# A change to a kernel

A Trainium2 kernel in raw Bass. Each change is traced through the code before it is run; then its result is given, and at the end why.

## The inputs

From the reference program:

~~~python
kernel_name = 'mk_decoder_postln_d1_seqx_r4_6bf86f'
~~~

The reference program's inputs, by name, type and shape:

~~~text
x: float32 [16, 100, 512]
ctx_512: float32 [16, 361, 128]
L0_attn_Wq: float32 [512, 512]
L0_attn_bq: float32 [512]
L0_attn_Wk: float32 [128, 512]
L0_attn_bk: float32 [128]
L0_attn_Wv: float32 [128, 512]
L0_attn_bv: float32 [128]
L0_attn_Wo: float32 [512, 512]
L0_attn_bo: float32 [512]
L0_xattn_Wq: float32 [512, 512]
L0_xattn_Wkv_expand: float32 [1024, 128]
L0_xattn_Wout: float32 [512, 512]
L0_ffn_gate_w: float32 [8, 512]
L0_ffn_expert_w: float32 [8, 512, 512]
L0_ffn_expert_b: float32 [8, 512]
~~~

## The kernel

This version passes the check below. Parts that the changes do not touch are left out, as marked.

~~~python
from contextlib import ExitStack
import concourse.bass as bass
from concourse import mybir
F32 = mybir.dt.float32
F32R = mybir.dt.float32r
U32 = mybir.dt.uint32
ALU = mybir.AluOpType
ACT = mybir.ActivationFunctionType
AX_X = mybir.AxisListType.X
B, T, D, P = 16, 100, 512, 128
KC = D // P
HQ, HKV, HD = 32, 8, 16
J = HQ // HKV
XH, XD = 16, 32
XC = 4
KVW = HKV * HD
QKW = D + KVW
QKVW = D + 2 * KVW
E = 8
EPS = 1e-5
SELF_SCALE = HD ** -0.5
CROSS_SCALE = XD ** -0.5
VPITCH = P + HD
XRECIPS = 6
GB = 4
NG = B // GB
GT = GB * T
LO = 32
def build_decoder(nc, x, xT, ctxT, w_qkv, b_qkv, w_o, b_o, w_xkv, w_xq, w_xo, w_gate, w_exp, b_exp,
                  rope_cos, rope_sin, ident_c, select_c, causal_c, causal_t_c, expert_ids_c, out):
    with ExitStack() as ctx:
        def sb(name, shape, dt=F32, stack=ctx):
            return stack.enter_context(nc.sbuf_tensor(name, shape, dt))
        def sem(name):
            return ctx.enter_context(nc.semaphore(name))
# ... lines 36 to 118 left out
        moe_zeroed = sem("moe_zeroed")
        gate_loaded = sem("gate_loaded")
        ids_loaded = sem("ids_loaded")
        eb_loaded = sem("eb_loaded")
# ... lines 123 to 125 left out
        t2_even = sem("t2_even")
        t2_odd = sem("t2_odd")
        gate_done = sem("gate_done")
        logits_ready = sem("logits_ready")
        top_ready = sem("top_ready")
        top_index = sem("top_index")
        top_step = sem("top_step")
# ... lines 133 to 141 left out
        xg_split = sem("xg_split")
        xg_used = sem("xg_used")
        y_done = sem("y_done")
        summed_t = sem("summed_t")
        yt_done = sem("yt_done")
        ew_high = sem("ew_high")
        ew_split = sem("ew_split")
        fin_stats = sem("fin_stats")
        fin_mom = sem("fin_mom")
        fin_eps = sem("fin_eps")
        fin_rstd = sem("fin_rstd")
        fin_ready = sem("fin_ready")
        qkv_loaded = [sem(f"qkv_loaded{k}") for k in range(4)]
        w_loaded = {n: sem(f"w_loaded_{n}") for n in ("o", "xkv", "xq", "xo")}
        ew_loaded = [sem(f"ew_loaded{e}") for e in range(E)]
        fin_free = [sem(f"fin_free{i}") for i in range(GB)]
        banks = ctx.enter_context(nc.psum_tensor("banks", [P, 8, 512], F32))
        PJ = [banks[:, 0, :], banks[:, 1, :]]
        PT = [banks[:, 2, :], banks[:, 3, :]]
        PU = [banks[:, 4, :], banks[:, 5, :]]
        PO = [banks[:, 6, :], banks[:, 7, :]]
        TB = [banks[:, i, :] for i in (2, 3, 0, 1)]
        PY = [banks[:, 4 + i, :] for i in range(KC)]
        with ExitStack() as same_place:
            def room(name, shape, dt=F32):
                return sb(name, shape, dt, same_place)
            gT = room("gT", [P, NG, GT], F32R)
            gT_hi, gT_lo = gT[0:E], gT[LO:LO + E]
            sumT = room("sumT", [P, KC, GT])
            eb_in = sumT[0:E].rearrange("e c n -> e (c n)")[:, 0:D]
            eb_hi = room("eb_hi", [P, D], F32R)
            eb_lo = room("eb_lo", [P, D], F32R)
            spread = room("spread", [P, E], F32R)
            pick = room("pick", [T, 2, B, E])
            fin = room("fin", [T, GB, D])
            with ExitStack() as same_again:
                xg_in1 = sb("xg_in1", [P, KC, GB, T], F32, same_again)
            xg_lo1 = room("xg_lo1", [P, KC, GB, T], F32R)
        x2_full = sb("x2", [P, B, D])
        x2 = x2_full[0:T]
        w_landing = x2_full[:].rearrange("p b d -> p (b d)")
        ident = sb("ident", [P, P])
        ident_r = sb("ident_r", [P, P], F32R)
        minus_half = sb("minus_half", [T, 1])
        eps_col = sb("eps_col", [T, 1])
        def three_passes(out, a_hi, a_lo, b_hi, b_lo, first=True, last=True):
            nc.tensor.matmul(out, a_hi, b_hi, start=first, stop=False)
            nc.tensor.matmul(out, a_hi, b_lo, start=False, stop=False)
            return nc.tensor.matmul(out, a_lo, b_hi, start=False, stop=last)
        with ExitStack() as attn:
            def asb(name, shape, dt=F32):
                return sb(name, shape, dt, attn)
            weights = [("qkv", w_qkv, KC, QKVW), ("o", w_o, KC, D), ("xkv", w_xkv, 1, 2 * D),
                       ("xq", w_xq, KC, D), ("xo", w_xo, KC, D)]
            w_order = {name: i for i, (name, *_) in enumerate(weights[1:])}
# ... lines 197 to 258 left out
            def chunked(src):
                return src.rearrange("(c p) n -> p c n", p=P)
            def pipeline(eng, step):
                for it in range(3):
                    step(it, True, it >= 1, it >= 2, True)
                with eng.Fori(3, B - 1) as it:
                    step(it, True, True, True, True)
                step(B - 1, True, True, True, False)
                step(B, False, True, True, False)
                step(B + 1, False, False, True, False)
            with nc.Block() as block:
                @block.sync
                def _(sp):
                    def load_weight(n, src):
                        sp.dma_start(landing[n], chunked(src)).then_inc(w_loaded[n], 16)
                    def load_xT(b):
                        sp.wait_ge(x_split, b)
                        sp.dma_start(xT_in[:], xT.rearrange("(c p) (b t) -> b p c t", p=P, t=T)[b])\
                          .then_inc(xT_loaded, 16)
                    def load_xin(b):
                        sp.wait_ge(xres_ready, b)
                        sp.dma_start(xin[:], x[b]).then_inc(xin_loaded, 16)
                    def load_ctx(b):
                        sp.wait_ge(c_split, b)
                        sp.dma_start(cT_in[:], ctxT.rearrange("p (b t) -> b p t", t=T)[b])\
                          .then_inc(ctx_loaded, 16)
                    load_xT(0)
                    for k in range(KC):
                        sp.dma_start(landing["qkv"][:, k], chunked(w_qkv)[:, k]).then_inc(qkv_loaded[k], 16)
                    for dst, src in ((ident, ident_c), (bias_qkv, b_qkv), (cos_t, rope_cos), (sin_t, rope_sin),
                                     (bias_o, b_o), (select_in, select_c), (causal_in, causal_c), (causal_t_in, causal_t_c)):
                        sp.dma_start(dst[:], src).then_inc(const_loaded, 16)
# ... lines 291 to 296 left out
                    def step(it, self_, cross, outp, more):
                        if more:
                            load_xT(it + 1)
                            load_xin(it + 1)
                            load_ctx(it + 1)
                    pipeline(sp, step)
                @block.scalar
                def _(act):
                    def copy(dst, src):
                        return nc.scalar.activation(dst, src, ACT.Copy)
                    def split_weight(n):
                        act.wait_ge(w_loaded[n], 16)
                        copy(w_hi[n][:], landing[n]).then_inc(w_high, 1)
                    def split_x(b):
                        act.wait_ge(xT_loaded, 16 * b + 16)
                        act.wait_ge(kv_done, b)
                        copy(xT_hi[:], xT_in[:]).then_inc(x_high, 1)
                    def copy_kT(b):
                        act.wait_ge(kt_done, b + 1)
                        for strip in range(4):
                            rows = slice(32 * strip, 32 * strip + 32)
                            copy(kT[rows, :, :, strip, :], PO[0][rows, 0:4 * T].rearrange("p (s h t) -> p s h t", s=2, h=2))\
                                .then_inc(kt_read, 1)
                    def high_qk(b):
                        act.wait_ge(roped, b + 1)
                        copy(q_parts[:, :, 0, :], qk[:, 0:D].rearrange("t (h d) -> t h d", d=HD))\
                            .then_inc(q_high, 1)
                        for dup in range(2):
                            copy(k_parts[:, 0, :, dup, :], qk[:, D:QKW].rearrange("t (h d) -> t h d", d=HD))\
                                .then_inc(k_high, 1)
# ... lines 327 to 330 left out
                    act.wait_ge(const_loaded, 16 * 8)
                    copy(ident_r[:], ident[:]).then_inc(const_ready, 1)
                    copy(select[:], select_in[:]).then_inc(const_ready, 1)
                    copy(causal[:], causal_in).then_inc(const_ready, 1)
# ... lines 335 to 338 left out
                    def step(it, self_, cross, outp, more):
                        b, c, y = it, it - 1, it - 2
                        if self_:
                            for n in range(2):
                                act.wait_ge(qt_done, 2 * b + n + 1)
                                copy(qT[:, n], PJ[n][:, 0:4 * T]).then_inc(qt_read, 1)
                        if cross:
                            act.wait_ge(x1t_done, c + 1)
# ... lines 347 to 349 left out
                            act.wait_ge(xv_done, c + 1)
                            copy(xv_wide[:, :, 0:XD], PJ[1][0:T, :].rearrange("t (h d) -> t h d", d=XD))\
                                .then_inc(xv_copied, 1)
                        if self_:
                            act.wait_ge(ctx_loaded, 16 * b + 16)
                            copy(cT_hi[:], cT_in[:]).then_inc(c_high, 1)
                        if isinstance(it, int) and it == 0:
                            for n in ("o", "xkv", "xq"):
                                split_weight(n)
                        if more:
                            split_x(b + 1)
                        if cross:
                            act.wait_ge(xq_done, c + 1)
                            copy(xq_tok[:], PJ[0][0:T, :]).then_inc(xq_copied, 1)
                        if outp:
                            act.wait_ge(cross_norm, 4 * y + 4)
                            copy(oxT_hi[:], oxT[:]).then_inc(oxt_high, 1)
                        if cross:
                            act.wait_ge(xqt_done, c + 1)
                            for strip in range(4):
                                rows = slice(32 * strip, 32 * strip + 32)
                                copy(xqT_hi[rows, :, strip, :], PJ[1][rows, 0:XC * T].rearrange("p (c t) -> p c t", c=XC))\
                                    .then_inc(xqt_high, 1)
                            act.wait_ge(xkt_done, c + 1)
# ... lines 374 to 390 left out
                        if cross:
                            act.wait_ge(mxt_done, c + 1)
                            copy(xmaxT[:], PJ[1][:, 0:XC * T]).then_inc(mxt_read, 1)
                        if isinstance(it, int) and it == 1:
                            split_weight("xo")
                        for i in range(XC):
# ... lines 397 to 401 left out
                            if cross:
                                act.wait_ge(stx_done, 4 * c + i + 1)
                                if self_:
                                    act.wait_ge(pv_done, 8 * b + 4 + i + 1)
                                else:
                                    act.wait_ge(pvx_done, 4 * c + i - 3)
                                nc.scalar.activation(probs[:, i], PU[i % 2][0:T, 0:XC * T], ACT.Exp,
# ... lines 409 to 414 left out
                    def split_x(b):
                        pool.wait_ge(x_high, b + 1)
                        nc.gpsimd.tensor_tensor(xT_lo[:], xT_in[:], xT_hi[:].bitcast(F32), ALU.subtract)\
                            .then_inc(x_split, 1)
# ... lines 419 to 479 left out
                def _(dve):
                    v = nc.vector
                    def low_part(dst, src, hi):
                        return v.tensor_tensor(dst, src, hi.bitcast(F32), ALU.subtract)
                    def split_weight(n):
                        dve.wait_ge(w_high, w_order[n] + 1)
                        low_part(w_lo[n][:], landing[n], w_hi[n][:]).then_inc(w_ready, 1)
# ... lines 487 to 514 left out
                    def low_q(b):
                        dve.wait_ge(q_high, b + 1)
                        low_part(q_parts[:, :, 1, :], qk[:, 0:D].rearrange("t (h d) -> t h d", d=HD),
                                 q_parts[:, :, 0, :]).then_inc(q_split, 1)
                    def cross_reciprocals(half, first, last):
                        cols = slice(first * T, last * T)
                        v.reciprocal(xrecip[:, cols], PT[half][:, cols]).then_inc(xrecip_done, 1)
                    def cross_normalise(i):
                        at = 64 * (i % 2)
                        v.tensor_tensor(oxT[XD * i:XD * i + XD, :], PT[i // 2][at:at + XD, 0:XC * T],
                                        xrecip[at + XD:at + 2 * XD, :], ALU.mult).then_inc(cross_norm, 1)
                    rotate(0, False)
                    low_q(0)
                    def step(it, self_, cross, outp, more):
# ... lines 529 to 555 left out
                        if cross:
                            for strip in range(4):
                                rows = slice(32 * strip, 32 * strip + 32)
                                dve.wait_ge(xqt_high, 4 * c + strip + 1)
                                low_part(xqT_lo[rows, :, strip, :], PJ[1][rows, 0:XC * T].rearrange("p (c t) -> p c t", c=XC),
                                         xqT_hi[rows, :, strip, :]).then_inc(xqt_split, 1)
                            dve.wait_ge(xkt_high, c + 1)
                            low_part(xkT_lo[:], PO[0][:, 0:XC * T].rearrange("p (c t) -> p c t", c=XC), xkT_hi[:])\
                                .then_inc(xkt_split, 1)
                        if outp:
                            dve.wait_ge(wxo_done, y + 1)
                            dve.wait_ge(x1_kept, y + 1)
                            v.tensor_tensor(summed_y[:], PT[0][0:T, :], x1_old[:], ALU.add).then_inc(yres_added, 1)
                            dve.wait_ge(yres_added, y + 1)
                            v.bn_stats(ystats[:], summed_y[:]).then_inc(ystats_done, 1)
                            dve.wait_ge(const_ready, 12)
                            dve.wait_ge(ystats_done, y + 1)
                            v.bn_aggr(ymoments[:], ystats[:]).then_inc(ymom_done, 1)
                        for i in range(XC):
                            if cross:
                                dve.wait_ge(sx_done, 4 * c + i + 1)
                                bank = (PJ[0], PT[1])[i % 2]
                                v.reduce_max(xrow_max[:, i].rearrange("q (h r) -> q h r", h=XC)[:, :, 2], bank[0:T, 0:XC * T].rearrange("q (c k) -> q c k", c=XC),
                                             AX_X).then_inc(sx_max, 1)
                            if i == 1 and outp:
# ... lines 581 to 583 left out
                        if self_:
                            for half in range(2):
# ... lines 586 to 591 left out
                                v.tensor_tensor(oT[64 * half:64 * half + 64, :], PO[half][0:P // 2, 0:J * T], recip[:],
                                                ALU.mult).then_inc(self_norm, 1)
                        if isinstance(it, int) and it == 1:
                            split_weight("xo")
                        if self_:
# ... lines 597 to 609 left out
                        if self_:
# ... lines 611 to 615 left out
                            dve.wait_ge(res_added, b + 1)
                            v.bn_stats(stats[:], summed[:]).then_inc(stats_done, 1)
                            dve.wait_ge(const_ready, 12)
                            dve.wait_ge(stats_done, b + 1)
# ... lines 620 to 634 left out
                    pipeline(dve, step)
                @block.tensor
                def _(pe):
                    mm = nc.tensor.matmul
                    def transposed(bank, tok):
                        for k in range(KC):
                            last = nc.tensor.transpose(bank[:, k * T:(k + 1) * T], tok[:, k * P:(k + 1) * P], ident[0:T, 0:T])
                        return last
                    def project_chunk(out, a_hi, a_lo, n, k, cols=slice(0, D)):
                        return three_passes(out, a_hi[:, k, :], a_lo[:, k, :], w_hi[n][:, k, cols], w_lo[n][:, k, cols],
                                            k == 0, k == KC - 1)
                    def project_qkv(k):
                        last_q = project_chunk(PJ[0][0:T, :], xT_hi, xT_lo, "qkv", k)
                        last_kv = project_chunk(PJ[1][0:T, 0:2 * KVW], xT_hi, xT_lo, "qkv", k, slice(D, QKVW))
                        if k == KC - 1:
                            last_q.then_inc(q_done, 1)
                            last_kv.then_inc(kv_done, 1)
                    def transpose_k(b):
                        pe.wait_ge(k_split, 2 * b + 2)
                        parts = k_parts[:].rearrange("t s h u d -> t (s h u d)")
                        for m in range(4):
                            last = mm(PO[0][:, m * T:(m + 1) * T], parts[:, m * P:(m + 1) * P], ident_r[0:T, 0:T],
                                      start=True, stop=True)
                        last.then_inc(kt_done, 1)
# ... lines 659 to 665 left out
                    def step(it, self_, cross, outp, more):
                        b, c, y = it, it - 1, it - 2
                        if self_:
# ... lines 669 to 671 left out
                            for n in range(2):
                                for m in range(4):
                                    last = mm(PJ[n][:, m * T:(m + 1) * T], parts[:, (4 * n + m) * P:(4 * n + m + 1) * P],
                                              ident_r[0:T, 0:T], start=True, stop=True)
                                last.then_inc(qt_done, 1)
                        if cross:
                            pe.wait_ge(x1_ready, c + 1)
                            transposed(PO[1], x1).then_inc(x1t_done, 1)
                            if isinstance(it, int) and it == 1:
                                pe.wait_ge(w_ready, w_order["xkv"] + 1)
                            pe.wait_ge(c_split, c + 1)
                            three_passes(PU[1][0:T, :], cT_hi[:], cT_lo[:], w_hi["xkv"][:, 0, 0:D], w_lo["xkv"][:, 0, 0:D])\
                                .then_inc(xk_done, 1)
                        for g in range(HKV):
                            if g == 1 and cross:
                                if self_:
                                    pe.wait_ge(qt_read, 2 * b + 2)
                                three_passes(PJ[1][0:T, :], cT_hi[:], cT_lo[:], w_hi["xkv"][:, 0, D:2 * D],
                                             w_lo["xkv"][:, 0, D:2 * D]).then_inc(xv_done, 1)
                                if isinstance(it, int) and it == 1:
                                    pe.wait_ge(w_ready, w_order["xq"] + 1)
                            if self_:
# ... lines 694 to 705 left out
                            if cross and 1 <= g <= KC:
                                if g == 1:
                                    pe.wait_ge(x1t_split, c + 1)
                                last = project_chunk(PJ[0][0:T, :], x1T_hi, x1T_lo, "xq", g - 1)
                                if g == KC:
                                    last.then_inc(xq_done, 1)
                        if cross:
                            pe.wait_ge(xv_copied, c + 1)
                            pe.wait_ge(xq_copied, c + 1)
                            transposed(PJ[1], xq_tok).then_inc(xqt_done, 1)
                            transposed(PO[0], xk_tok).then_inc(xkt_done, 1)
                        if self_:
# ... lines 718 to 721 left out
                        if outp:
                            if isinstance(it, int) and it == 2:
                                pe.wait_ge(w_ready, w_order["xo"] + 1)
                            pe.wait_ge(oxt_split, y + 1)
                            for k in range(KC):
                                last = project_chunk(PT[0][0:T, :], oxT_hi, oxT_lo, "xo", k)
                            last.then_inc(wxo_done, 1)
                        def cross_scores(i):
                            bank = (PJ[0], PT[1])[i % 2]
                            if i >= 2:
                                pe.wait_ge(sx_max, 4 * c + i - 1)
                            mm(bank[0:T, 0:XC * T].rearrange("q (h k) -> q h k", h=XC), ident_r[0:T, 0:T],
                               causal[:].unsqueeze(1).to_broadcast([T, XC, T]), start=True, stop=False)
                            for h in range(XC):
                                last = mm(bank[0:T, h * T:(h + 1) * T], xqT_hi[:, h, i, :], xkT_hi[:, h, :],
                                          start=False, stop=h == XC - 1)
                            last.then_inc(sx_done, 1)
                        def scores_t(g):
                            gh, bank = g // 4, PU[g % 2][0:T, 0:J * T]
                            mm(bank, select[:, g:g + 1].to_broadcast([P, T]), maxT[:], start=True, stop=False)
                            mm(bank, kT[:, 0, gh, g % 4, :], qT[:, gh], start=False, stop=False)
                            mm(bank, kT[:, 1, gh, g % 4, :], qT[:, gh], start=False, stop=True)\
                                .then_inc(st_done, 1)
                        def values(g):
                            pe.wait_ge(exp_done, 8 * b + g + 1)
                            stationary = v_wide[:, g // 4].rearrange("k h n -> k (h n)")[:, (g % 4) * P:(g % 4 + 1) * P]
                            mm(PO[g // 4][:, 0:J * T], stationary, probs[:, g % 4].rearrange("k j q -> k (j q)"),
                               start=(g % 4 == 0), stop=(g % 4 == 3)).then_inc(pv_done, 1)
# ... lines 750 to 762 left out
                        if cross:
                            pe.wait_ge(sx_max, 4 * c + 4)
                            for h in range(4):
                                last = mm(PJ[1][:, h * T:(h + 1) * T], xrow_max[:, h, :], ident_r[0:T, 0:T], start=True, stop=True)
                            last.then_inc(mxt_done, 1)
                        if self_:
# ... lines 769 to 773 left out
                        def cross_scores_t(n):
                            bank = PU[n % 2][0:T, 0:XC * T].rearrange("k (s q) -> k s q", s=4)
                            mm(bank, ident_r[0:T, 0:T], causal_t[:].unsqueeze(1).to_broadcast([T, XC, T]), start=True, stop=False)
                            bank = PU[n % 2][0:T, 0:XC * T]
                            mm(bank, select[:, HKV + n:HKV + n + 1].to_broadcast([P, T]), xmaxT[:], start=False, stop=False)
                            three_passes(bank, xkT_hi[:, n, :], xkT_lo[:, n, :], xqT_hi[:, n], xqT_lo[:, n], False, True)\
                                .then_inc(stx_done, 1)
                        def cross_values(n):
                            pe.wait_ge(expx_done, 4 * c + n + 1)
                            for i in range(4):
                                last = mm(PT[n // 2][64 * (n % 2):64 * (n % 2) + 64, i * T:(i + 1) * T],
                                          xv_wide[:, XC * i + n, :], probs[:, n, i, :], start=True, stop=True)
                            last.then_inc(pvx_done, 1)
# ... lines 787 to 796 left out
                        if self_:
                            if isinstance(it, int) and it == 0:
                                pe.wait_ge(w_ready, w_order["o"] + 1)
                            pe.wait_ge(ot_split, b + 1)
# ... lines 801 to 815 left out
                    pipeline(pe, step)
        x2T = sb("x2T", [P, NG, GB, KC, T])
        ew_hi = [sb(f"ew_hi{e}", [P, KC, D], F32R) for e in range(E)]
        xg_hi = [sb(f"xg_hi{i}", [P, KC, GB, T], F32R) for i in range(2)]
        with ExitStack() as same_place:
            ew_in = [sb(f"ew_in{e}", [P, KC, D], F32, same_place) for e in range(E)]
            xg_in = [sb("xg_in0", [P, KC, GB, T], F32, same_place), xg_in1]
        ew_lo = [sb(f"ew_lo{e}", [P, KC, D], F32R) for e in range(E)]
        xg_lo = [sb("xg_lo0", [P, KC, GB, T], F32R), xg_lo1]
        gate_in = sb("gate_in", [P, KC, E])
        ids = sb("ids", [T, E])
        logits = sb("logits", [T, B, E])
        top = sb("top", [T, B, 8])
        top_at = sb("top_at", [T, B, 8], U32)
        top_atf = sb("top_atf", [T, B, 2])
        diff = sb("diff", [T, B])
        ex = sb("ex", [T, B])
        denom = sb("denom", [T, B])
        share = sb("share", [T, 2, B])
        gates = sb("gates", [T, B, E])
        fstats = sb("fstats", [T, GB, 6])
        fmoments = sb("fmoments", [T, GB, 2])
        fvar = sb("fvar", [T, GB])
        frstd = sb("frstd", [T, GB])
        def groups(eng, group):
            group(0)
            with eng.Fori(1, NG) as tg:
                group(tg)
        with nc.Block() as block:
            @block.sync
            def _(sp):
                def load_expert(e):
                    sp.dma_start(ew_in[e][:], w_exp.rearrange("e (c p) n -> e p c n", p=P)[e])\
                      .then_inc(ew_loaded[e], 16)
                sp.dma_start(gate_in[:], w_gate.rearrange("(c p) e -> p c e", p=P)).then_inc(gate_loaded, 16)
                load_expert(0)
                sp.dma_start(ids[:], expert_ids_c).then_inc(ids_loaded, 16)
                for e in range(1, E):
                    load_expert(e)
                sp.wait_ge(t2_done, B)
                sp.dma_start(eb_in, b_exp).then_inc(eb_loaded, 16)
                with sp.Fori(0, NG) as tg:
                    for i in range(GB):
                        sp.wait_ge(fin_ready, tg * GB + i + 1)
                        sp.dma_start(out[tg * GB + i], fin[:, i, :]).then_inc(fin_free[i], 16)
                for i in range(GB):
                    sp.wait_ge(fin_free[i], 16 * (NG + 1))
            @block.scalar
            def _(act):
                def copy(dst, src):
                    return nc.scalar.activation(dst, src, ACT.Copy)
                def high_expert(e):
                    act.wait_ge(ew_loaded[e], 16)
                    copy(ew_hi[e][:], ew_in[e][:]).then_inc(ew_high, 1)
                def logits_copy(g):
                    act.wait_ge(gate_done, g + 1)
                    copy(logits[:, g * GB:(g + 1) * GB], PT[0][0:T, 0:GB * E].rearrange("t (b e) -> t b e", b=GB))\
                        .then_inc(logits_ready, 1)
                    act.wait_ge(diff_done, g + 1)
                    nc.scalar.activation(ex[:, g * GB:(g + 1) * GB], diff[:, g * GB:(g + 1) * GB], ACT.Exp).then_inc(top_exp, 1)
                def gates_copy(g):
                    act.wait_ge(gt_done, g + 1)
                    copy(gT_hi[:, g], PT[1][0:E, 0:GT]).then_inc(gt_high, 1)
                for b in range(0, B, 2):
                    act.wait_ge(t2_done, b + 1)
                    copy(x2T[:, b // GB, b % GB], TB[b % 4][:, 0:KC * T]).then_inc(t2_even, 1)
                logits_copy(0)
                high_expert(0)
                act.wait_ge(moe_zeroed, 3)
                gates_copy(0)
                high_expert(1)
                def group(tg):
                    for e in range(E):
                        act.wait_ge(scaled, tg * E + e + 1)
                        copy(xg_hi[e % 2][:], xg_in[e % 2][:]).then_inc(xg_high, 1)
                        if isinstance(tg, int):
                            if e % 2 == 0 and 0 < e // 2 < NG:
                                logits_copy(e // 2)
                            if e % 2 == 1 and 0 < e // 2 < NG:
                                gates_copy(e // 2)
                            if e + 2 < E:
                                high_expert(e + 2)
                            if e == 4:
                                act.wait_ge(eb_loaded, 16)
                                copy(eb_hi[0:E], eb_in).then_inc(eb_high, 1)
                                copy(eb_hi[LO:LO + E], eb_in).then_inc(eb_high, 1)
                groups(act, group)
            @block.gpsimd
            def _(pool):
                pool.wait_ge(t2_done, B)
                nc.gpsimd.memset(gT[:].bitcast(F32), 0.0).then_inc(moe_zeroed, 1)
                nc.gpsimd.memset(eb_hi[:].bitcast(F32), 0.0).then_inc(moe_zeroed, 1)
                nc.gpsimd.memset(eb_lo[:].bitcast(F32), 0.0).then_inc(moe_zeroed, 1)
                nc.gpsimd.tensor_tensor(spread[:], ident[:, 0:E], ident[:, LO:LO + E], ALU.add).then_inc(eb_split, 1)
                for i in range(GB):
                    nc.gpsimd.memset(fin[:, i, 0:1], 0.0).then_inc(fin_free[i], 16)
                for e in range(E):
                    pool.wait_ge(ew_high, e + 1)
                    nc.gpsimd.tensor_tensor(ew_lo[e][:], ew_in[e][:], ew_hi[e][:].bitcast(F32), ALU.subtract)\
                        .then_inc(ew_split, 1)
                pool.wait_ge(moe_zeroed, 3)
                pool.wait_ge(eb_high, 2)
                nc.gpsimd.tensor_tensor(eb_lo[0:E], eb_in, eb_hi[0:E].bitcast(F32), ALU.subtract).then_inc(eb_split, 1)
                with pool.Fori(0, NG) as tg:
                    for i in range(GB):
                        pool.wait_ge(fin_mom, tg * GB + i + 1)
                        nc.gpsimd.tensor_tensor(fvar[:, i:i + 1], fmoments[:, i, 1:2], eps_col[:], ALU.add)\
                            .then_inc(fin_eps, 1)
                        pool.wait_ge(fin_eps, tg * GB + i + 1)
                        nc.gpsimd.tensor_tensor(frstd[:, i:i + 1], fvar[:, i:i + 1], minus_half[:], ALU.pow)\
                            .then_inc(fin_rstd, 1)
            @block.vector
            def _(dve):
                v = nc.vector
                def route(g):
                    at = slice(g * GB, (g + 1) * GB)
                    dve.wait_ge(logits_ready, g + 1)
                    for b in range(g * GB, (g + 1) * GB):
                        v.max(top[:, b, :], logits[:, b, :]).then_inc(top_ready, 1)
                    for b in range(g * GB, (g + 1) * GB):
                        dve.wait_ge(top_ready, b + 1)
                        v.max_index(top_at[:, b, :], top[:, b, :], logits[:, b, :]).then_inc(top_index, 1)
                    v.tensor_tensor(diff[:, at], top[:, at, 1], top[:, at, 0], ALU.subtract).then_inc(diff_done, 1)
                    dve.wait_ge(top_index, (g + 1) * GB)
                    v.tensor_copy(top_atf[:, at], top_at[:, at, 0:2]).then_inc(top_step, 1)
                    dve.wait_ge(ids_loaded, 16)
                    dve.wait_ge(top_step, 8 * g + 1)
                    for r in range(2):
                        v.tensor_tensor(pick[:, r, at], ids[:].unsqueeze(1).to_broadcast([T, GB, E]),
                                        top_atf[:, at, r].unsqueeze(2).to_broadcast([T, GB, E]), ALU.is_equal)\
                            .then_inc(top_step, 1)
                    dve.wait_ge(top_exp, g + 1)
                    v.tensor_scalar(denom[:, at], ex[:, at], 1.0, None, ALU.add).then_inc(top_step, 1)
                    dve.wait_ge(top_step, 8 * g + 4)
                    v.reciprocal(share[:, 0, at], denom[:, at]).then_inc(top_step, 1)
                    dve.wait_ge(top_step, 8 * g + 5)
                    v.tensor_tensor(share[:, 1, at], ex[:, at], share[:, 0, at], ALU.mult).then_inc(top_step, 1)
                    dve.wait_ge(top_step, 8 * g + 6)
                    for r in range(2):
                        v.tensor_tensor(pick[:, r, at], pick[:, r, at], share[:, r, at].unsqueeze(2).to_broadcast([T, GB, E]),
                                        ALU.mult).then_inc(top_step, 1)
                    dve.wait_ge(top_step, 8 * g + 8)
                    v.tensor_tensor(gates[:, at], pick[:, 0, at], pick[:, 1, at], ALU.add).then_inc(gates_ready, 1)
                def low_gates(g):
                    dve.wait_ge(gt_high, g + 1)
                    v.tensor_tensor(gT_lo[:, g], PT[1][0:E, 0:GT], gT_hi[:, g].bitcast(F32), ALU.subtract)\
                        .then_inc(gt_split, 1)
                for b in range(1, B, 2):
                    dve.wait_ge(t2_done, b + 1)
                    v.tensor_copy(x2T[:, b // GB, b % GB], TB[b % 4][:, 0:KC * T].rearrange("p (c t) -> p c t", c=KC))\
                        .then_inc(t2_odd, 1)
                route(0)
                low_gates(0)
                def scale(tg, e, fill=False):
                    n, s = tg * E + e, e % 2
                    dve.wait_ge(gb_done, n + 1)
                    if not fill:
                        dve.wait_ge(xg_used, n - 1)
                    v.tensor_tensor(xg_in[s][:], x2T[:, tg].rearrange("p b c t -> p c b t"),
                                    PJ[s][:, 0:GT].rearrange("p (b t) -> p b t", b=GB).unsqueeze(1)
                                    .to_broadcast([P, KC, GB, T]), ALU.mult).then_inc(scaled, 1)
                    dve.wait_ge(xg_high, n + 1)
                    v.tensor_tensor(xg_lo[s][:], xg_in[s][:], xg_hi[s][:].bitcast(F32), ALU.subtract)\
                        .then_inc(xg_split, 1)
                def add_residual(tg):
                    for oc in range(KC):
                        if oc < KC - 1:
                            dve.wait_ge(y_done, tg * (KC - 1) + oc + 1)
                        else:
                            dve.wait_ge(xg_used, tg * E + E)
                        v.tensor_tensor(sumT[:, oc].rearrange("p (b t) -> p b t", b=GB),
                                        PY[oc][:, 0:GT].rearrange("p (b t) -> p b t", b=GB), x2T[:, tg, :, oc, :], ALU.add)\
                            .then_inc(summed_t, 1)
                def normalise(tg, pair):
                    for i in (2 * pair, 2 * pair + 1):
                        dve.wait_ge(yt_done, tg * GB + i + 1)
                        v.bn_stats(fstats[:, i, :], PT[i % 2][0:T, :]).then_inc(fin_stats, 1)
                        dve.wait_ge(const_ready, 12)
                        dve.wait_ge(fin_stats, tg * GB + i + 1)
                        v.bn_aggr(fmoments[:, i, :], fstats[:, i, :]).then_inc(fin_mom, 1)
                    for i in (2 * pair, 2 * pair + 1):
                        dve.wait_ge(fin_rstd, tg * GB + i + 1)
                        dve.wait_ge(fin_free[i], 16 * (tg + 1))
                        v.tensor_scalar(fin[:, i, :], PT[i % 2][0:T, :], fmoments[:, i, 0:1], frstd[:, i:i + 1],
                                        ALU.subtract, ALU.mult).then_inc(fin_ready, 1)
                scale(0, 0, fill=True)
                scale(0, 1, fill=True)
                for e in range(2, E):
                    scale(0, e)
                    if e % 2 == 0 and e // 2 < NG:
                        route(e // 2)
                    if e % 2 == 1 and e // 2 < NG:
                        low_gates(e // 2)
                with dve.Fori(1, NG) as tg:
                    scale(tg, 0)
                    add_residual(tg - 1)
                    for e in range(1, E):
                        scale(tg, e)
                        if e == 2:
                            normalise(tg - 1, 0)
                        if e == 5:
                            normalise(tg - 1, 1)
                add_residual(NG - 1)
                normalise(NG - 1, 0)
                normalise(NG - 1, 1)
            @block.tensor
            def _(pe):
                mm = nc.tensor.matmul
                def gate_logits(g):
                    for b in range(g * GB, (g + 1) * GB):
                        for k in range(KC):
                            last = mm(PT[0][0:T, (b % GB) * E:(b % GB) * E + E], x2T[:, g, b % GB, k, :], gate_in[:, k, :],
                                      start=k == 0, stop=k == KC - 1)
                    last.then_inc(gate_done, 1)
                def transpose_gates(g):
                    pe.wait_ge(gates_ready, g + 1)
                    for i in range(GB):
                        last = nc.tensor.transpose(PT[1][0:E, i * T:(i + 1) * T], gates[:, g * GB + i, :], ident[0:T, 0:T])
                    last.then_inc(gt_done, 1)
                for b in range(B):
                    if b >= 4:
                        if b % 2 == 0:
                            pe.wait_ge(t2_even, (b - 4) // 2 + 1)
                        else:
                            pe.wait_ge(t2_odd, (b - 4) // 2 + 1)
                    for k in range(KC):
                        last = nc.tensor.transpose(TB[b % 4][:, k * T:(k + 1) * T], x2[:, b, k * P:(k + 1) * P], ident[0:T, 0:T])
                    last.then_inc(t2_done, 1)
                pe.wait_ge(gate_loaded, 16)
                pe.wait_ge(t2_even, B // 2)
                pe.wait_ge(t2_odd, B // 2)
                gate_logits(0)
                transpose_gates(0)
                pe.wait_ge(eb_split, 1)
                def spread_gates(tg, e, fill=False):
                    if not fill:
                        pe.wait_ge(scaled, tg * E + e - 1)
                    mm(PJ[e % 2][:, 0:GT], spread[:, e:e + 1].to_broadcast([P, P]), gT[:, tg], start=True, stop=True)\
                        .then_inc(gb_done, 1)
                def expert(tg, e):
                    pe.wait_ge(xg_split, tg * E + e + 1)
                    first = isinstance(tg, int) and tg == 0
                    if first:
                        pe.wait_ge(ew_split, e + 1)
                    for oc in range(KC):
                        cols, acc = slice(oc * P, (oc + 1) * P), PY[oc][:, 0:GT]
                        if e == 0 and not first:
                            pe.wait_ge(summed_t, (tg - 1) * KC + oc + 1)
                        if e == E - 1:
                            if first and oc == 0:
                                pe.wait_ge(eb_split, 2)
                            mm(acc, eb_hi[:, cols], gT[:, tg], start=False, stop=False)
                            mm(acc, eb_lo[:, cols], gT[:, tg], start=False, stop=False)
                        for k in range(KC):
                            last = three_passes(acc, ew_hi[e][:, k, cols], ew_lo[e][:, k, cols], xg_hi[e % 2][:, k], xg_lo[e % 2][:, k],
                                                e == 0 and k == 0, e == E - 1 and k == KC - 1)
                        if oc == KC - 1:
                            last.then_inc(xg_used, 1)
                        elif e == E - 1:
                            last.then_inc(y_done, 1)
                def back(tg, pair):
                    for i in (2 * pair, 2 * pair + 1):
                        if pair == 0:
                            pe.wait_ge(summed_t, tg * KC + KC)
                        else:
                            pe.wait_ge(fin_ready, tg * GB + i - 1)
                        for k in range(KC):
                            last = nc.tensor.transpose(PT[i % 2][0:T, k * P:(k + 1) * P], sumT[:, k, i * T:(i + 1) * T], ident[:])
                        last.then_inc(yt_done, 1)
                pe.wait_ge(gt_split, 1)
                spread_gates(0, 0, fill=True)
                for e in range(E):
                    if e + 1 < E:
                        spread_gates(0, e + 1, fill=e == 0)
                    else:
                        spread_gates(1, 0)
                    expert(0, e)
                    if e % 2 == 0 and 0 < e // 2 < NG:
                        transpose_gates(e // 2)
                    if e % 2 == 0 and e // 2 + 1 < NG:
                        gate_logits(e // 2 + 1)
                pe.wait_ge(gt_split, NG)
                with pe.Fori(1, NG - 1) as tg:
                    for e in range(E):
                        if e + 1 < E:
                            spread_gates(tg, e + 1)
                        else:
                            spread_gates(tg + 1, 0)
                        expert(tg, e)
# ... lines 1105 to 1108 left out
                for e in range(E):
                    if e + 1 < E:
                        spread_gates(NG - 1, e + 1)
                    expert(NG - 1, e)
                    if e == 0:
                        back(NG - 2, 0)
                    if e == 3:
                        back(NG - 2, 1)
                back(NG - 1, 0)
                back(NG - 1, 1)
def kernel(x, ctx_512, L0_attn_Wq, L0_attn_bq, L0_attn_Wk, L0_attn_bk, L0_attn_Wv, L0_attn_bv, L0_attn_Wo, L0_attn_bo,
           L0_xattn_Wq, L0_xattn_Wkv_expand, L0_xattn_Wout, L0_ffn_gate_w, L0_ffn_expert_w, L0_ffn_expert_b):
# ... lines 1121 to 1123 left out
    def q_order(w):
        return w.reshape(2, 4, J, HD, -1).transpose(0, 2, 1, 3, 4).reshape(D, -1)
    def x_order(w):
        return w.reshape(4, XC, XD, -1).transpose(1, 0, 2, 3).reshape(D, -1)
    def rows(v):
        return np.broadcast_to(np.asarray(v)[None, :], (T, v.shape[0]))
    x, ctx = np.asarray(x), np.asarray(ctx_512)
    wq, bq = q_order(np.asarray(L0_attn_Wq)), q_order(np.asarray(L0_attn_bq)[:, None])[:, 0]
# ... lines 1132 to 1141 left out
    arrays = {
# ... lines 1143 to 1156 left out
        "rope_sin": np.concatenate([-sin, sin], 1),
        "ident": np.eye(P, dtype=np.float32),
        "select": select,
        "causal": causal,
# ... lines 1161 to 1165 left out
    args = [nc.dram_tensor(k, v.shape, mybir.dt.from_np(v.dtype), kind="ExternalInput").ap() for k, v in arrays.items()]
    args.append(nc.dram_tensor("out", (B, T, D), F32, kind="ExternalOutput").ap())
    build_decoder(nc, *args)
    r = run_bass_kernel_spmd(nc, [arrays], core_ids=[0])
    return r.results[0]["out"]
~~~

## The check

Each version is built for the chip and then run in the instruction-level simulator with its race detector on. The run must end, and the outputs must be finite and agree with the reference within bounds. A version can fail by a data race, a semaphore race, a deadlock, NaN or inf, wrong values, a read of memory that it has not written, or a refusal by the build. The simulator fills memory that was never written with NaN and refuses most reads of bytes that still belong to an earlier tile. The race detector takes semaphore waits and drains, with what follows from them, as order. Queue order serves between TensorE's matmuls and transposes, except in the row-tile case below; on another engine it does not order a compute instruction's write after an earlier compute instruction's read, whatever the distance. It also counts as data races, when nothing orders them, two engines on one PSUM bank and 32-partition quadrant, reads included; two matmuls from different row tiles of one tiling mode into one bank and quadrant; and two Pool instructions in which different Q7 cores both read or both write the same 16 partitions, the cores being counted from each operand's start partition. A wait on an engine's compute instruction covers its earlier compute instructions. Most reads of SBUF or PSUM bytes last written under another tensor's name are refused, padding included.

## Change 1, to the kernel above

~~~diff
--- before.py
+++ after.py
@@ -160,8 +160,8 @@
         PT = [banks[:, 2, :], banks[:, 3, :]]
         PU = [banks[:, 4, :], banks[:, 5, :]]
         PO = [banks[:, 6, :], banks[:, 7, :]]
-        TB = [banks[:, i, :] for i in (2, 3, 0, 1)]
         PY = [banks[:, 4 + i, :] for i in range(KC)]
+        TB = PY
         with ExitStack() as same_place:
             def room(name, shape, dt=F32):
                 return sb(name, shape, dt, same_place)
@@ -837,6 +837,10 @@
         fmoments = sb("fmoments", [T, GB, 2])
         fvar = sb("fvar", [T, GB])
         frstd = sb("frstd", [T, GB])
+        def last_group(tg):
+            return isinstance(tg, int) and tg == NG - 1
+        def back_bank(tg):
+            return PT + PJ if last_group(tg) else PT + PT
         def groups(eng, group):
             group(0)
             with eng.Fori(1, NG) as tg:
@@ -871,6 +875,7 @@
                     act.wait_ge(gate_done, g + 1)
                     copy(logits[:, g * GB:(g + 1) * GB], PT[0][0:T, 0:GB * E].rearrange("t (b e) -> t b e", b=GB))\
                         .then_inc(logits_ready, 1)
+                def top_exps(g):
                     act.wait_ge(diff_done, g + 1)
                     nc.scalar.activation(ex[:, g * GB:(g + 1) * GB], diff[:, g * GB:(g + 1) * GB], ACT.Exp).then_inc(top_exp, 1)
                 def gates_copy(g):
@@ -879,7 +884,10 @@
                 for b in range(0, B, 2):
                     act.wait_ge(t2_done, b + 1)
                     copy(x2T[:, b // GB, b % GB], TB[b % 4][:, 0:KC * T]).then_inc(t2_even, 1)
-                logits_copy(0)
+                    if b == GB:
+                        logits_copy(0)
+                    if b == GB + 2:
+                        top_exps(0)
                 high_expert(0)
                 act.wait_ge(moe_zeroed, 3)
                 gates_copy(0)
@@ -891,6 +899,7 @@
                         if isinstance(tg, int):
                             if e % 2 == 0 and 0 < e // 2 < NG:
                                 logits_copy(e // 2)
+                                top_exps(e // 2)
                             if e % 2 == 1 and 0 < e // 2 < NG:
                                 gates_copy(e // 2)
                             if e + 2 < E:
@@ -964,7 +973,8 @@
                     dve.wait_ge(t2_done, b + 1)
                     v.tensor_copy(x2T[:, b // GB, b % GB], TB[b % 4][:, 0:KC * T].rearrange("p (c t) -> p c t", c=KC))\
                         .then_inc(t2_odd, 1)
-                route(0)
+                    if b == GB + 1:
+                        route(0)
                 low_gates(0)
                 def scale(tg, e, fill=False):
                     n, s = tg * E + e, e % 2
@@ -987,16 +997,17 @@
                                         PY[oc][:, 0:GT].rearrange("p (b t) -> p b t", b=GB), x2T[:, tg, :, oc, :], ALU.add)\
                             .then_inc(summed_t, 1)
                 def normalise(tg, pair):
+                    bank = back_bank(tg)
                     for i in (2 * pair, 2 * pair + 1):
                         dve.wait_ge(yt_done, tg * GB + i + 1)
-                        v.bn_stats(fstats[:, i, :], PT[i % 2][0:T, :]).then_inc(fin_stats, 1)
+                        v.bn_stats(fstats[:, i, :], bank[i][0:T, :]).then_inc(fin_stats, 1)
                         dve.wait_ge(const_ready, 12)
                         dve.wait_ge(fin_stats, tg * GB + i + 1)
                         v.bn_aggr(fmoments[:, i, :], fstats[:, i, :]).then_inc(fin_mom, 1)
                     for i in (2 * pair, 2 * pair + 1):
                         dve.wait_ge(fin_rstd, tg * GB + i + 1)
                         dve.wait_ge(fin_free[i], 16 * (tg + 1))
-                        v.tensor_scalar(fin[:, i, :], PT[i % 2][0:T, :], fmoments[:, i, 0:1], frstd[:, i:i + 1],
+                        v.tensor_scalar(fin[:, i, :], bank[i][0:T, :], fmoments[:, i, 0:1], frstd[:, i:i + 1],
                                         ALU.subtract, ALU.mult).then_inc(fin_ready, 1)
                 scale(0, 0, fill=True)
                 scale(0, 1, fill=True)
@@ -1038,14 +1049,16 @@
                             pe.wait_ge(t2_even, (b - 4) // 2 + 1)
                         else:
                             pe.wait_ge(t2_odd, (b - 4) // 2 + 1)
+                    if b == GB + 2:
+                        pe.wait_ge(gate_loaded, 16)
+                        pe.wait_ge(t2_odd, GB // 2)
+                        gate_logits(0)
                     for k in range(KC):
                         last = nc.tensor.transpose(TB[b % 4][:, k * T:(k + 1) * T], x2[:, b, k * P:(k + 1) * P], ident[0:T, 0:T])
                     last.then_inc(t2_done, 1)
-                pe.wait_ge(gate_loaded, 16)
+                transpose_gates(0)
                 pe.wait_ge(t2_even, B // 2)
                 pe.wait_ge(t2_odd, B // 2)
-                gate_logits(0)
-                transpose_gates(0)
                 pe.wait_ge(eb_split, 1)
                 def spread_gates(tg, e, fill=False):
                     if not fill:
@@ -1075,12 +1088,12 @@
                             last.then_inc(y_done, 1)
                 def back(tg, pair):
                     for i in (2 * pair, 2 * pair + 1):
-                        if pair == 0:
+                        if pair == 0 or last_group(tg):
                             pe.wait_ge(summed_t, tg * KC + KC)
                         else:
                             pe.wait_ge(fin_ready, tg * GB + i - 1)
                         for k in range(KC):
-                            last = nc.tensor.transpose(PT[i % 2][0:T, k * P:(k + 1) * P], sumT[:, k, i * T:(i + 1) * T], ident[:])
+                            last = nc.tensor.transpose(back_bank(tg)[i][0:T, k * P:(k + 1) * P], sumT[:, k, i * T:(i + 1) * T], ident[:])
                         last.then_inc(yt_done, 1)
                 pe.wait_ge(gt_split, 1)
                 spread_gates(0, 0, fill=True)
~~~

### Trace

1. The diff, hunk by hunk.
- `TB = PY`: the x2 transposes move from banks 2, 3, 0, 1 to banks 4 to 7.
- `last_group`, `back_bank`: banks PT+PJ (2, 3, 0, 1) for group 3, PT+PT otherwise.
- ACT: the exp half of `logits_copy` becomes `top_exps` (diff_done, top_exp, `ex`).
- ACT even loop: `logits_copy(0)` runs after the copy of b=4, `top_exps(0)` after b=6. In `group`, both are called together.
- DVE: `route(0)` moves inside the odd loop, after b=5. It touches `top`, `top_at`, `diff`, `top_atf`, `pick`, `denom`, `share` and `gates`.
- DVE `normalise`: reads `bank[i]`.
- PE: waits plus `gate_logits(0)` move before the transposes of b=6. `transpose_gates(0)` follows the loop, before the t2_even/t2_odd waits.
- PE `back`: group 3 waits on summed_t only and writes `back_bank(tg)[i]`.

2. TB on banks 4 to 7. Even b uses banks 4 and 6 (ACT), odd b uses 5 and 7 (DVE). Reuse: b=4 waits t2_even ≥ 1 (copy of 0), b=5 t2_odd ≥ 1 (copy of 1), b=6 t2_even ≥ 2 (copy of 2), b=7 t2_odd ≥ 2 (copy of 3), b=15 t2_odd ≥ 6 (copy of 11). Each bank is read before it is overwritten. `expert(0, 0)` starts on bank 4 only after `pe.wait_ge(t2_even, B // 2)` and the t2_odd twin, so all 16 copies are finished. Closed.

3. `gate_logits(0)` before b=6 reads x2T for b=0..3. b=0 and 2 come from ACT: t2_even ≥ 2 at b=6. b=1 and 3 come from DVE: the new `pe.wait_ge(t2_odd, GB // 2)` is 2. gate_in is covered by gate_loaded ≥ 16. The output is bank 2, which no x2 transpose uses now. Matmul columns 0..31 of bank 2 are read by ACT after gate_done ≥ 1. Closed.

4. Does the new interleave deadlock? PE passes b=5, needs two copies from each engine, then increments gate_done to 1. ACT copies b=4 (t2_done ≥ 5) and then waits gate_done ≥ 1: available. logits_ready becomes 1. DVE copies b=5 (t2_done ≥ 6), enters route(0), and increments diff_done after the maxima. ACT copies b=6 (t2_done ≥ 7), which PE reaches without help from route(0), then waits diff_done ≥ 1 and increments top_exp. DVE continues. PE at b=11 needs t2_odd ≥ 4, the copy of b=7, which follows route(0). ids_loaded comes from an unconditional DMA. No cycle.

5. top_step in route(0): 1 after the copy, 3 after both compares, 4 after denom, 5, 6, then 8 after both products. The waits 1, 4, 5, 6, 8 match. top_index reaches 4 against the wait for `(g + 1) * GB` = 4. Counts agree.

6. Which bytes does route(0) write, now that it runs while PE is still transposing? `logits`, `top`, `diff`, `ex`, `denom`, `share` and `gates` are allocated after x2. `pick` is not: it is `room("pick", [T, 2, B, E])` inside the first `same_place` stack. That stack closes, and then `x2_full = sb("x2", [P, B, D])` is allocated from the same start. The Pool and sync lines that wait `t2_done, B` before touching gT, eb_hi and eb_in show the same sharing.

Offsets per partition from the shared start:
- gT: 4·400·4 = 6400, bytes 0 to 6400.
- sumT: 4·400·4 = 6400, to 12800.
- eb_hi and eb_lo: 2048 each, to 16896.
- spread: 32, to 16928.
- pick: 2·16·8·4 = 1024, bytes 16928 to 17952.

x2 gives each b 2048 bytes, so b=8 occupies 16384 to 18432. All of `pick` lies inside x2[:, 8, :]. For g=0, r=0 writes 16928 to 17056, and r=1 writes 17440 to 17568. In x2 these are columns 136 to 167 and 264 to 295 of b=8, in the same partitions 0 to 99. A few bytes of alignment would not move it out of b=8.

7. Is PE's read of x2[:, 8] ordered before these writes? The read is `nc.tensor.transpose(TB[b % 4]..., x2[:, b, k * P:(k + 1) * P], ...)` at b=8, k=1 and k=2, signalled by t2_done = 9. Waits on DVE before the first `pick` write: t2_done ≥ 6 (b=5), logits_ready ≥ 1, top_ready, top_index, ids_loaded, top_step. logits_ready follows gate_done ≥ 1, which PE signals before b=6, and ACT's own t2_done ≥ 5. None implies t2_done ≥ 9. The second pair of writes, the products into `pick`, adds top_exp ≥ 1, which implies t2_done ≥ 7 only. Again short of 9.

In the other direction, PE at b=8 waits t2_even ≥ 3, the ACT copy of b=4; that says nothing about DVE's compares. So neither order is fixed.

Before the change, `gate_logits(0)` stood after the transposes of all 16 batches on PE, so gate_done, logits_ready and hence `pick` came after every x2 read. The move takes that away.

8. Which symptom comes first? After gate_done, PE goes through b=6, 7, 8 with no dependence on the route. DVE must wait for an ACT copy, then issue four max, four max_index, a subtract, a convert, and wait for ids. PE most likely reads b=8 first, and the later write is an unordered write after read. If the write came first, the read would meet bytes under the name `pick`; that is the less likely schedule.

9. Remaining places. `transpose_gates(0)` waits gates_ready ≥ 1, writes bank 3, and is free of the x2 traffic. gT is still protected: gates_copy(0) follows `moe_zeroed, 3`, which follows t2_done = 16. `gate_logits(1)` overwrites bank 2 after `expert(0, 0)`, whose xg_split wait follows DVE's route(0) and therefore the logits read.

10. Group 3 tail: banks 0 and 1 were last read by scale(3, 6) and scale(3, 7) on DVE. back(3, 0) and back(3, 1) wait summed_t ≥ 16, incremented after those reads. Banks 2 and 3 were last read in normalise(2, 1), also before add_residual(3). Four distinct banks, so dropping the fin_ready waits harms nothing: each `bank[i]` read has its own yt_done wait, 13 to 16. Closed.

11. Weighing: bank moves, counts and the tail hold. The early route(0) writes `pick` over x2's batch 8 while PE's transpose of that batch is unordered with it. This exists on every schedule as a missing order, so the forecast is a data race in SBUF between a VectorE write and a TensorE read.

Verdict before the run: it fails with a data race (chance of passing: 4 in 100).

### Result

The version failed with a data race.

~~~text
RaceCondition: Single-core race (core 0)
WRITE(pick) without proper synchronization with prior op READ(x2) which is PE instruction #3538, but this WRITE is only synchronized with PE instructions through #3528.
Prior Instruction I-3424 :  PE Matmult out=[dt.float32@banks_set+2148:[[4096, 128], [1, 100]]] in=[dt.float32@ident_set:[[128, 100], [1, 100]], dt.float32@x2_set+4224:[[8192, 100], [1, 128]]] start_tensor_calc=True stop_tensor_calc=True is_transpose=True tile_size=(128, 128) tile_position=(0, 0) 
Current Instruction I-3001 : DVE TensorTensor wait:S[top_step]>=1 out=[dt.float32@pick_set:[[256, 100], [1, 32]]] in=[dt.float32@ids_set:[[8, 100], [0, 4], [1, 8]], dt.float32@top_atf_set:[[32, 100], [2, 4], [0, 8]]] op=AluOpType.is_equal  update:S[top_step]++1
~~~

## Trying a fix

Steps 6 and 7 found it: `x2_set+4224` is b=8, k=1, transpose #3538; DVE's compare into `pick`, I-3001, is ordered with PE only through #3528. `route` must require `t2_done` of 9 before its first `pick` write; later waits cover the products too.

~~~diff
--- before.py
+++ after.py
@@ -948,4 +948,5 @@
                     dve.wait_ge(top_index, (g + 1) * GB)
                     v.tensor_copy(top_atf[:, at], top_at[:, at, 0:2]).then_inc(top_step, 1)
+                    dve.wait_ge(t2_done, 2 * GB + 1)
                     dve.wait_ge(ids_loaded, 16)
                     dve.wait_ge(top_step, 8 * g + 1)
~~~

Count 9 covers all four transposes of b=8, and `pick` ends at byte 17952, before b=9. No cycle appears: b=8 needs `t2_even` 3 and b=7 needs `t2_odd` 2, both given before this wait; `diff_done` is issued earlier, so ACT goes on. Later groups find the count met. The remaining risk is a second fault in the moved banks or the tail, which recounting does not show. Chance of passing: 92 in 100.

The patched version passed the check.

The run confirms that the race is gone and that the moved lines build, end and agree with the reference; it was not run on a chip. The patch cures the fault and gives up the overlap of the compares with the transposes up to b=8. "later waits cover the products too" holds only through the new wait, which stands before the products on DVE: `top_exp` alone implies only `t2_done` ≥ 7. "must" is too strong: bytes for `pick` away from the batches that PE has still to read would also do, where they fit.

## Why change 1 failed

The deciding rule, from the Trainium skill's architecture page, is that engines synchronize only through semaphores. Before the change, `gate_logits(0)` followed the transposes of all 16 batches on PE, so `gate_done`, then `logits_ready`, put every read of `x2` before `route(0)`. A chip is exposed too: a late PE would transpose overwritten tokens, though PE likely runs ahead (not run).

The trace in hindsight. The forecast was right. Steps 6 and 7 decided it, and the message confirms both. Step 8's choice of an unordered write after a read is settled by the reported READ then WRITE. The patched version keeps the bank move, the early `gate_logits(0)` and `route(0)`, and the four-bank tail, and it passes, which agrees with steps 2 to 5, 9 and 10.

To carry over. When work is moved earlier in a kernel whose tensors share bytes through closed allocation stacks, compute the byte range of each tensor that the moved work writes and check that its waits cover the last use of the older tensor there.
